# A change to a kernel

A Trainium2 kernel in Tile for eight cores. Each change is traced through the code before it is run; then its result is given, and at the end why.

## The kernel

This version passes the check below.

~~~python
import numpy as np
from concourse import bass, mybir
from concourse.libnrt import PhysicalAddress, get_dma_mask_from_physical, logical_to_physical_core_id
from concourse.masks import make_identity
ACT = mybir.ActivationFunctionType
OP = mybir.AluOpType
AX = mybir.AxisListType
F32 = mybir.dt.float32
BF = mybir.dt.bfloat16
CORES = ("core_a", "core_b", "hbm")
NB = 2
NT = 5
P = 128
def input_shard_spec():
    return {"x": (CORES, None, None, None), "txt": (CORES, None, None)}
def kernel(tc, ins, outs):
    nc = tc.nc
    out = outs[0]
    x, txt = ins["x"], ins["txt"]
    recv = nc.dram_tensor("recv", [8 * NB, NT * P, 256], BF)
    wdr = nc.dram_tensor("wdr", [NB * NT, 16 * P], BF)
    with tc.sbuf_pool(name="const", bufs=1) as cp, tc.sbuf_pool(name="work", bufs=2) as wp, \
            tc.psum_pool(name="ps", bufs=2) as pp:
        early = tc.sbuf_pool(name="early", bufs=1)
        ep = early.__enter__()
        def bank2():
            return pp.tile([P, 2, 512], F32, tag="s", name="s")
        def acc():
            return pp.tile([P, 512], F32, tag="acc", name="acc")
        def tbank(shape, dt=BF):
            return pp.tile(shape, dt, tag="t", name="t")
        xs = {}
        for b in range(NB):
            for t in range(4):
                xs[b, t] = ep.tile([P, 1024], BF, name=f"x{b}{t}")
        txts = cp.tile([P, NB, 256], BF, name="txts")
        ws_n = ep.tile([P, 2, 256], BF, name="ws_n")
        wbc = ep.tile([P, 1024], BF, name="wbc")
        wn = {n: ep.tile([P, 2, 256], BF, name=f"w{n}n") for n in "qkvo"}
        def load_x(b, t):
            nc.sync.dma_start(out=xs[b, t][:], in_=x[b, t * P:(t + 1) * P, :, :].rearrange("p i d -> p (i d)"))
        nc.sync.dma_start(out=ws_n[:], in_=ins["L0_tok_weighted_sum"][:, :].rearrange("(h p) i -> p h i", p=P))
        nc.scalar.dma_start(out=wbc[:], in_=ins["L0_tok_weight"][:, :].rearrange("o d -> (o d)").partition_broadcast(P))
        load_x(0, 0)
        nc.scalar.dma_start(out=txts[:], in_=txt[:, :, :].rearrange("b p c -> p b c"))
        load_x(0, 1)
        for n in "vo":
            nc.scalar.dma_start(out=wn[n][:], in_=ins[f"L0_attn_W{n}"][:, :].rearrange("(h p) i -> p h i", p=P))
        load_x(0, 2)
        for n in "qk":
            nc.scalar.dma_start(out=wn[n][:], in_=ins[f"L0_attn_W{n}"][:, :].rearrange("(h p) i -> p h i", p=P))
        load_x(0, 3)
        bv = cp.tile([P, 2], BF, name="bv")
        nc.gpsimd.dma_start(out=bv[:], in_=ins["L0_attn_bv"][:].rearrange("(h p) -> p h", p=P))
        bo = cp.tile([P, 256], BF, name="bo")
        nc.gpsimd.dma_start(out=bo[:], in_=ins["L0_attn_bo"][:].partition_broadcast(P))
        bqk = cp.tile([P, 2, 4], BF, name="bqk")
        bqkf = cp.tile([P, 2, 4], F32, name="bqkf")
        nc.gpsimd.memset(bqk[:], 0.0)
        for j in range(4):
            nc.gpsimd.memset(bqk[32 * j:32 * j + 32, 1, :], 1.0)
        for n in range(2):
            src = ins["L0_attn_b" + "qk"[n]][:].rearrange("(g j d) -> j d g", j=4, d=16)
            for j in range(4):
                nc.gpsimd.dma_start(out=bqk[32 * j:32 * j + 16, n, :], in_=src[j])
        nc.gpsimd.tensor_copy(bqkf[:], bqk[:])
        sim = cp.tile([P, 2, 16], BF, name="sim")
        nc.gpsimd.dma_start(out=sim[:], in_=ins["L0_ffn_sim_matrix"][:, :].rearrange("(p h) e -> p h e", p=P))
        gt = cp.tile([P, 16], BF, name="gt")
        nc.gpsimd.dma_start(out=gt[:], in_=ins["L0_ffn_gates"][:].partition_broadcast(P))
        wq, wk, wv = (cp.tile([P, 16, 2, 128], BF, name=f"moe_{n}") for n in "qkv")
        wo = cp.tile([P, 16, 256], BF, name="moe_o")
        for t in range(4):
            load_x(1, t)
        for n, w in (("q", wq), ("k", wk), ("v", wv)):
            nc.sync.dma_start(out=w[:], in_=ins[f"L0_ffn_{n}_proj"][:, :, :].rearrange("e (p h) c -> p e h c", p=P))
        nc.sync.dma_start(out=wo[:], in_=ins["L0_ffn_o_proj"][:, :, :].rearrange("e h c -> h e c"))
        ident = cp.tile([P, P], BF, name="ident")
        make_identity(nc, ident[:])
        onesf = cp.tile([P, P], F32, name="onesf")
        nc.vector.memset(onesf[:], 1.0)
        mj = cp.tile([P, 4], F32, name="mj")
        nc.vector.memset(mj[:], 0.0)
        for j in range(4):
            nc.vector.memset(mj[32 * j:32 * j + 32, j:j + 1], 1.0)
        mhalf = cp.tile([P, 16], F32, name="mhalf")
        nc.gpsimd.memset(mhalf[:], -0.5)
        io16 = cp.tile([P, 16], F32, name="io16")
        nc.gpsimd.iota(io16[:], pattern=[[1, 16]], base=0, channel_multiplier=0, allow_small_or_imprecise_dtypes=True)
        def transposed(src, dst_view, eng):
            ps = tbank([P, 2, 2, P])
            for ch in range(2):
                for oh in range(2):
                    nc.tensor.transpose(ps[:, ch, oh, :], src[:, oh, ch * P:(ch + 1) * P], ident[:])
            eng(dst_view, ps)
        wc = ep.tile([P, 2, 4, 256], BF, name="wc")
        wsT = ep.tile([P, 2, 256], BF, name="wsT")
        transposed(ws_n, wsT, lambda d, ps: nc.vector.tensor_copy(d[:], ps[:].rearrange("p a b c -> p a (b c)")))
        wbv = wbc[:].rearrange("p (o d) -> p d o", d=4)
        for ih in range(2):
            for d in range(4):
                nc.vector.tensor_mul(wc[:, ih, d, :], wsT[:, ih, :], wbv[:, d, :])
        wqkT = []
        for n in "qk":
            w = cp.tile([P, 2, 16, 32], BF, name=f"w{n}T")
            nc.gpsimd.memset(w[:], 0.0)
            for ch in range(2):
                pass
            ps = tbank([P, 2, 2, P])
            for ch in range(2):
                for oh in range(2):
                    nc.tensor.transpose(ps[:, ch, oh, :], wn[n][:, oh, ch * P:(ch + 1) * P], ident[:])
            for ch in range(2):
                nc.scalar.copy(w[:, ch, :, 0:16], ps[:, ch, :, :].rearrange("p a (h d) -> p (a h) d", d=16))
            wqkT.append(w)
        wvT = cp.tile([P, 2, 256], BF, name="wvT")
        woT = cp.tile([P, 2, 256], BF, name="woT")
        transposed(wn["v"], wvT, lambda d, ps: nc.scalar.copy(d[:], ps[:].rearrange("p a b c -> p a (b c)")))
        transposed(wn["o"], woT, lambda d, ps: nc.scalar.copy(d[:], ps[:].rearrange("p a b c -> p a (b c)")))
        b2 = cp.tile([P, 256], F32, name="b2")
        ps = acc()
        for ch in range(2):
            nc.tensor.matmul(ps[:, 0:256], lhsT=bv[:, ch:ch + 1].to_broadcast([P, P]), rhs=woT[:, ch, :], start=ch == 0, stop=ch == 1)
        nc.vector.tensor_add(b2[:], ps[:, 0:256], bo[:])
        simf = cp.tile([P, 2, 16], F32, name="simf")
        sn = cp.tile([P, 2, 16], BF, name="sn")
        snn = cp.tile([P, 16], F32, name="snn")
        sig = cp.tile([P, 16], F32, name="sig")
        nc.vector.tensor_mul(simf[:], sim[:], sim[:])
        ps = tbank([P, 16], F32)
        for ch in range(2):
            nc.tensor.matmul(ps[:], lhsT=onesf[:], rhs=simf[:, ch, :], start=ch == 0, stop=ch == 1)
        nc.vector.tensor_copy(snn[:], ps[:])
        nc.vector.tensor_scalar(snn[:], snn[:], 1e-24, None, op0=OP.max)
        nc.gpsimd.tensor_tensor(snn[:], snn[:], mhalf[:], op=OP.pow)
        nc.vector.tensor_mul(sn[:], sim[:], snn[:].unsqueeze(1).to_broadcast([P, 2, 16]))
        nc.scalar.activation(sig[:], gt[:], ACT.Tanh, scale=0.5)
        nc.vector.tensor_scalar(sig[:], sig[:], 0.5, 0.5, op0=OP.mult, op1=OP.add)
        hb = cp.tile([P, NB, NT, 256], F32, name="hb")
        xn1T = cp.tile([P, NB, 2, NT * P], BF, name="xn1T")
        kT = cp.tile([P, NB, 4, NT * P], BF, name="kT")
        qT = cp.tile([P, NB, 4, NT * P], BF, name="qT")
        v = cp.tile([P, NB, NT, 16, 17], BF, name="v")
        nc.gpsimd.memset(v[:], 1.0)
        neg = cp.tile([P, P], F32, name="neg")
        nc.gpsimd.memset(neg[:], 0.0)
        nc.gpsimd.affine_select(out=neg[:], in_=neg[:], compare_op=OP.is_ge, fill=-1e30, base=0, pattern=[[-1, P]], channel_multiplier=1)
        fq = cp.tile([P, NB, NT * P], BF, name="fq")
        fk = cp.tile([P, NB, NT * P], BF, name="fk")
        fv = cp.tile([P, NB, NT, P], BF, name="fv")
        outs_sb = cp.tile([P, NB, NT, 256], BF, name="outs_sb")
        def norm_tile(src, dst, norm=False):
            st = wp.tile([P, 6], F32, name="st", bufs=4)
            mv = wp.tile([P, 2], F32, name="mv", bufs=4)
            va = wp.tile([P, 2], F32, name="va", bufs=4)
            rs = wp.tile([P, 2], F32, name="rs", bufs=4)
            nc.vector.bn_stats(st[:], src)
            nc.vector.bn_aggr(mv[:], st[:])
            n = 1 + norm
            nc.vector.tensor_scalar(va[:, 0:1], mv[:, 1:2], 1e-5, None, op0=OP.add)
            if norm:
                nc.vector.tensor_scalar(va[:, 1:2], mv[:, 1:2], 256.0, 1e-36, op0=OP.mult, op1=OP.max)
            nc.gpsimd.tensor_tensor(rs[:, 0:n], va[:, 0:n], mhalf[:, 0:n], op=OP.pow)
            nc.vector.tensor_scalar(dst, src, mv[:, 0:1], rs[:, 0:1], op0=OP.subtract, op1=OP.mult)
            if norm:
                rn = wp.tile([P, 1], F32, name="rn", bufs=4)
                nc.vector.tensor_scalar(rn[:], rs[:, 1:2], va[:, 0:1], rs[:, 0:1], op0=OP.mult, op1=OP.mult)
                nc.vector.tensor_scalar(rn[:], rn[:], 1e12, None, op0=OP.min)
                return rn
        def tokenize(b, t):
            if True:
                if t < 4:
                    pt = tbank([P, 8, P])
                    xv = xs[b, t][:].rearrange("p (h i d) -> p h d i", h=2, d=4)
                    for ih in range(2):
                        for d in range(4):
                            nc.tensor.transpose(pt[:, ih * 4 + d, :], xv[:, ih, d, :], ident[:])
                    xT = ep.tile([P, 8, P], BF, name="xT", bufs=3)
                    nc.scalar.copy(xT[:, 0:4, :], pt[:, 0:4, :])
                    nc.vector.tensor_copy(xT[:, 4:8, :], pt[:, 4:8, :])
                    ph = acc()
                    for k in range(8):
                        nc.tensor.matmul(ph[:, 0:256], lhsT=xT[:, k, :], rhs=wc[:, k // 4, k % 4, :], start=k == 0, stop=k == 7)
                    h = ph[:, 0:256]
                else:
                    h = txts[:, b, :]
                nc.vector.tensor_add(hb[:, b, t, :], h, b2[:])
                xn = wp.tile([P, 256], BF, name="xn1")
                norm_tile(h, xn[:])
                pt = tbank([P, 2, P])
                for ch in range(2):
                    nc.tensor.transpose(pt[:, ch, :], xn[:, ch * P:(ch + 1) * P], ident[:])
                nc.scalar.copy(xn1T[:, b, :, t * P:(t + 1) * P], pt[:])
        def qkv(b):
            for n in range(2):
                for g in range(4):
                    ps = bank2()
                    pf = ps[:].rearrange("p a c -> p (a c)")
                    for lo, hi in ((0, 512), (512, 640)):
                        for ch in range(2):
                            nc.tensor.matmul(pf[:, lo:hi], lhsT=wqkT[n][:, ch, 4 * g:4 * g + 4, :].rearrange("p a c -> p (a c)"),
                                             rhs=xn1T[:, b, ch, lo:hi], start=ch == 0, stop=ch == 1)
                    nc.scalar.activation((qT, kT)[n][:, b, g, :], pf[:, 0:640], ACT.Identity, bias=bqkf[:, n, g:g + 1])
            for t in range(NT):
                ps = acc()
                for ch in range(2):
                    nc.tensor.matmul(ps[:, 0:256], lhsT=xn1T[:, b, ch, t * P:(t + 1) * P], rhs=wvT[:, ch, :], start=ch == 0, stop=ch == 1)
                nc.vector.tensor_copy(v[:, b, t, :, 0:16], ps[:, 0:256].rearrange("p (h d) -> p h d", d=16))
        def guard(b):
            ab = wp.tile([P, 2, 4], F32, name="ab")
            for n in range(2):
                nc.vector.tensor_reduce(ab[:, n, :], (qT, kT)[n][:, b, :, :], axis=AX.X, op=OP.max, apply_absolute_value=True)
            nc.vector.tensor_mul(ab[:, 0, :], ab[:, 0, :], ab[:, 1, :])
            hd = wp.tile([P, 4, 4], F32, name="hd")
            nc.vector.tensor_mul(hd[:], ab[:, 0, :].unsqueeze(2).to_broadcast([P, 4, 4]), mj[:].unsqueeze(1).to_broadcast([P, 4, 4]))
            ps = tbank([P, 16], F32)
            nc.tensor.matmul(ps[:], lhsT=onesf[:], rhs=hd[:].rearrange("p a b -> p (a b)"), start=True, stop=True)
            bd = wp.tile([P, 1], F32, name="bd")
            nc.vector.tensor_reduce(bd[:], ps[:], axis=AX.X, op=OP.max)
            fl = wp.tile([P, 1], mybir.dt.int32, name="fl")
            nc.vector.tensor_scalar(fl[:], bd[:], 300.0, None, op0=OP.is_le)
            safe = nc.values_load(fl[0:1, 0:1], engines=[mybir.EngineType.PE, mybir.EngineType.DVE], min_val=0, max_val=1)
            with tc.If(safe < 1):
                for qt in range(NT):
                    nk = (qt + 1) * P
                    mx = wp.tile([P, 4, 4, 32], BF, name="mx", bufs=1)
                    nc.vector.memset(mx[:], 0.0)
                    for h in range(16):
                        g, j = h // 4, h % 4
                        qh = wp.tile([P, P], BF, name="qh")
                        nc.vector.tensor_scalar(qh[:], qT[:, b, g, qt * P:nk], mj[:, j:j + 1], None, op0=OP.mult)
                        ps = bank2()
                        pf = ps[:].rearrange("p a c -> p (a c)")
                        for lo, hi in ((0, min(nk, 512)), (512, nk)):
                            if lo < hi:
                                nc.tensor.matmul(pf[:, lo:hi], lhsT=qh[:], rhs=kT[:, b, g, lo:hi], start=True, stop=True)
                        nc.vector.tensor_add(pf[:, nk - P:nk], pf[:, nk - P:nk], neg[:])
                        nc.vector.tensor_reduce(mx[:, g, j, 16:17], pf[:, 0:nk], axis=AX.X, op=OP.max, negate=True)
                    pt = tbank([P, 4, P])
                    for g in range(4):
                        nc.tensor.transpose(pt[:, g, :], mx[:, g, :, :].rearrange("p a c -> p (a c)"), ident[:])
                    nc.vector.tensor_add(qT[:, b, :, qt * P:nk], qT[:, b, :, qt * P:nk], pt[:])
        def attn(b, qt):
            pT = [wp.tile([P, qt + 1, 2, 4, P], BF, name="pT", tag="pT", bufs=3) for _ in range(2)]
            qz = wp.tile([P, 4, 4, P], BF, name="qz", bufs=3)
            for j in range(4):
                nc.vector.tensor_scalar(qz[:, :, j, :], qT[:, b, :, qt * P:(qt + 1) * P], mj[:, j:j + 1], None, op0=OP.mult)
            for kt in reversed(range(qt + 1)):
                for gp in range(2):
                    ps = bank2()
                    for gg in range(2):
                        g = 2 * gp + gg
                        nc.tensor.matmul(ps[:, gg, :], lhsT=kT[:, b, g, kt * P:(kt + 1) * P], rhs=qz[:, g, :, :], start=True, stop=True)
                    dst = pT[gp][:, kt, :, :, :].rearrange("p g j q -> p (g j q)")
                    nc.scalar.activation(dst, ps[:].rearrange("p a c -> p (a c)"), ACT.Exp, scale=0.25)
                    if kt == qt:
                        nc.gpsimd.affine_select(out=dst, in_=dst, compare_op=OP.is_ge, fill=0.0, base=0,
                                                pattern=[[0, 8], [1, P]], channel_multiplier=-1)
            po = acc()
            pv = po[:, 0:272].rearrange("p (h d) -> p h d", d=17)
            for h in range(16):
                for kt in range(qt + 1):
                    nc.tensor.matmul(pv[:, h, :], lhsT=pT[h // 8][:, kt, h // 4 % 2, h % 4, :], rhs=v[:, b, kt, h, :], start=kt == 0, stop=kt == qt)
            rc = wp.tile([P, 16, 1], F32, name="rc")
            nc.vector.reciprocal(rc[:], pv[:, :, 16:17])
            at = wp.tile([P, 256], BF, name="at")
            nc.vector.tensor_mul(at[:].rearrange("p (h d) -> p h d", d=16), pv[:, :, 0:16], rc[:].to_broadcast([P, 16, 16]))
            pt = tbank([P, 2, P])
            for ch in range(2):
                nc.tensor.transpose(pt[:, ch, :], at[:, ch * P:(ch + 1) * P], ident[:])
            aT = wp.tile([P, 2, P], BF, name="aT")
            nc.vector.tensor_copy(aT[:], pt[:])
            ph = acc()
            for ch in range(2):
                nc.tensor.matmul(ph[:, 0:256], lhsT=aT[:, ch, :], rhs=woT[:, ch, :], start=ch == 0, stop=ch == 1)
            nc.vector.tensor_add(hb[:, b, qt, :], ph[:, 0:256], hb[:, b, qt, :])
        wb = {}
        def route(b, t):
            xn = wp.tile([P, 256], BF, name="xn2")
            n2 = norm_tile(hb[:, b, t, :], xn[:], norm=True)
            pt = tbank([P, 2, P])
            xv = xn[:].rearrange("p (c h) -> p h c", h=2)
            for ch in range(2):
                nc.tensor.transpose(pt[:, ch, :], xv[:, ch, :], ident[:])
            xT = wp.tile([P, 2, P], BF, name="xn2T")
            nc.vector.tensor_copy(xT[:], pt[:])
            pl = tbank([P, 16], F32)
            for ch in range(2):
                nc.tensor.matmul(pl[:], lhsT=xT[:, ch, :], rhs=sn[:, ch, :], start=ch == 0, stop=ch == 1)
            lg = wp.tile([P, 16], F32, name="lg")
            nc.vector.scalar_tensor_tensor(lg[:], in0=pl[:], scalar=n2[:], in1=sig[:], op0=OP.mult, op1=OP.subtract)
            m8 = wp.tile([P, 8], F32, name="m8")
            i8 = wp.tile([P, 8], mybir.dt.uint32, name="i8")
            nc.vector.max_with_indices(m8[:], i8[:], lg[:])
            ie = wp.tile([P, 2], F32, name="ie")
            nc.vector.tensor_copy(ie[:], i8[:, 0:2])
            fb = wp.tile([P, 16], F32, name="fb")
            f2 = wp.tile([P, 16], F32, name="f2")
            nc.vector.tensor_scalar(f2[:], io16[:], ie[:, 1:2], None, op0=OP.is_equal)
            nc.vector.scalar_tensor_tensor(fb[:], in0=io16[:], scalar=ie[:, 0:1], in1=f2[:], op0=OP.is_equal, op1=OP.add)
            ia = wp.tile([P, 1], F32, name="ia")
            nc.vector.tensor_scalar(ia[:], m8[:, 0:1], 0.0, None, op0=OP.is_le)
            mk = wp.tile([P, 16], F32, name="mk")
            nc.vector.tensor_scalar(mk[:], lg[:], 0.0, None, op0=OP.is_gt)
            nc.vector.scalar_tensor_tensor(mk[:], in0=fb[:], scalar=ia[:], in1=mk[:], op0=OP.mult, op1=OP.add)
            gm = wp.tile([P, 1], F32, name="gm")
            nc.vector.tensor_scalar(gm[:], m8[:, 0:1], 0.0, -1.0, op0=OP.max, op1=OP.mult)
            nc.vector.tensor_scalar(lg[:], lg[:], 0.0, None, op0=OP.max)
            nc.scalar.activation(lg[:], lg[:], ACT.Exp, bias=gm[:])
            ws = wp.tile([P, 1], F32, name="ws")
            we = wp.tile([P, 16], F32, name="we")
            nc.vector.scalar_tensor_tensor(we[:], in0=lg[:], scalar=1.0, in1=mk[:], op0=OP.mult, op1=OP.mult, accum_out=ws[:])
            nc.vector.reciprocal(ws[:], ws[:])
            wbf = wp.tile([P, 16], BF, name="wbf")
            nc.vector.tensor_scalar(wbf[:], we[:], ws[:], None, op0=OP.mult)
            pw = tbank([16, P])
            nc.tensor.transpose(pw[:], wbf[:], ident[:])
            wt = wp.tile([16, P], BF, name="wt")
            nc.vector.tensor_copy(wt[:], pw[:])
            i = b * NT + t
            nc.sync.dma_start(out=wdr[i, :].rearrange("(e t) -> e t", e=16), in_=wt[:])
            w = wb[b, t] = lp.tile([P, 16, P], BF, name="wb", bufs=7)
            nc.sync.dma_start(out=w[:].rearrange("p e t -> p (e t)"), in_=wdr[i, :].partition_broadcast(P))
            return xT
        def moe(b, t, xT):
            w = wb[b, t]
            xw = []
            for i in range(4):
                xw.append(wp.tile([P, 4, 2, P], BF, name="xw", bufs=5))
                nc.vector.tensor_mul(xw[i][:], xT[:].unsqueeze(1).to_broadcast([P, 4, 2, P]), w[:, 4 * i:4 * i + 4, :].unsqueeze(2).to_broadcast([P, 4, 2, P]))
            for n, wt in enumerate((wq, wk, wv)):
                ps = acc()
                for i in range(32):
                    a, m = wt[:, i // 2, i % 2, :], xw[i // 8][:, i // 2 % 4, i % 2, :]
                    if n == 2:
                        a, m = m, a
                    nc.tensor.matmul(ps[:, 0:P], lhsT=a, rhs=m, start=i == 0, stop=i == 31)
                dst = fv[:, b, t, :] if n == 2 else (fq, fk)[n][:, b, t * P:(t + 1) * P]
                nc.vector.tensor_copy(dst, ps[:, 0:P])
        sc = float(1.0 / np.sqrt(128.0))
        def ffn(b, t):
            ps = bank2()
            pf = ps[:].rearrange("p a c -> p (a c)")
            for lo, hi in ((0, 512), (512, 640)):
                nc.tensor.matmul(pf[:, lo:hi], lhsT=fq[:, b, t * P:(t + 1) * P], rhs=fk[:, b, lo:hi], start=True, stop=True)
            m = wp.tile([P, 1], F32, name="fm")
            nc.vector.tensor_reduce(m[:], pf[:, 0:640], axis=AX.X, op=OP.max)
            nc.vector.tensor_scalar(m[:], m[:], -sc, None, op0=OP.mult)
            pr = wp.tile([P, 640], BF, name="pr")
            rsum = wp.tile([P, 1], F32, name="rsum")
            nc.scalar.activation(pr[:], pf[:, 0:640], ACT.Exp, scale=sc, bias=m[:], accum_out=rsum[:])
            nc.vector.reciprocal(rsum[:], rsum[:])
            pt = tbank([P, NT, P])
            for kt in range(NT):
                nc.tensor.transpose(pt[:, kt, :], pr[:, kt * P:(kt + 1) * P], ident[:])
            pT = wp.tile([P, NT, P], BF, name="fpT")
            nc.vector.tensor_copy(pT[:], pt[:])
            po = acc()
            for kt in range(NT):
                nc.tensor.matmul(po[:, 0:P], lhsT=fv[:, b, kt, :], rhs=pT[:, kt, :], start=kt == 0, stop=kt == NT - 1)
            oT = wp.tile([P, P], BF, name="oT")
            nc.vector.tensor_copy(oT[:], po[:, 0:P])
            ow = lp.tile([P, 16, P], BF, name="ow", bufs=1)
            nc.vector.tensor_mul(ow[:], oT[:].unsqueeze(1).to_broadcast([P, 16, P]), wb[b, t][:])
            pe = acc()
            for e in range(16):
                nc.tensor.matmul(pe[:, 0:256], lhsT=ow[:, e, :], rhs=wo[:, e, :], start=e == 0, stop=e == 15)
            nc.vector.scalar_tensor_tensor(outs_sb[:, b, t, :], in0=pe[:, 0:256], scalar=rsum[:], in1=hb[:, b, t, :], op0=OP.mult, op1=OP.add)
            nc.sync.dma_start(out=out[b, t * P:(t + 1) * P, :], in_=outs_sb[:, b, t, :])
        def routes(arm, r):
            base = arm.logical - arm.logical % 8
            dst = logical_to_physical_core_id(base, arm.node_id_4)
            mask = get_dma_mask_from_physical(logical_to_physical_core_id(base + r, arm.node_id_4), dst)
            return [i for i in range(16) if mask >> i & 1][:4], PhysicalAddress.from_phys(dst, node_id=arm.node_id_4)
        def send(c, s, b, t0, t1):
            for arm in tc.SwitchCoreId([mybir.EngineType.Pool], n=128):
                r = arm.logical % 8
                if r:
                    eng, pa = routes(arm, r)
                    c.remote_dma(recv[r * NB + b, t0 * P:t1 * P, :].rearrange("(t p) c -> p t c", p=P),
                                 outs_sb[:, b, t0:t1, :], remote_sem=c.sems[s], pid=pa.pnc, routing_id=pa.rid,
                                 dma_engine_mask=sum(1 << i for i in eng))
                elif s == 0:
                    c.wait_entry_barrier(synchronizes=[recv[:, :, :]])
        def collect(c, s, b, t0, t1):
            for arm in tc.SwitchCoreId([mybir.EngineType.Pool, mybir.EngineType.SP], n=128):
                if arm.logical % 8 == 0:
                    c.wait_inc(c.sems[s], sum(len(routes(arm, r)[0]) for r in range(1, 8)), acquire=[recv[:, :, :]])
                    tok = slice(t0 * P, t1 * P)
                    nc.sync.dma_start(out=out[:, :, :].rearrange("(r b) t c -> r b t c", b=NB)[1:8, b, tok, :],
                                      in_=recv[:, :, :].rearrange("(r b) t c -> r b t c", b=NB)[1:8, b, tok, :])
        for t in range(NT):
            tokenize(0, t)
        qkv(0)
        for t in range(NT):
            tokenize(1, t)
        qkv(1)
        early.__exit__(None, None, None)
        late = tc.sbuf_pool(name="late", bufs=1, reuse_waits="tile")
        lp = late.__enter__()
        with tc.collective(replica_groups=[list(range(8))], sems=3, shared_outs=[recv[:, :, :]]) as c:
            guard(0)
            for t in range(NT):
                attn(0, t)
                moe(0, t, route(0, t))
            guard(1)
            for t in range(NT):
                attn(1, t)
                xT = route(1, t)
                ffn(0, t)
                moe(1, t, xT)
            send(c, 0, 0, 0, NT)
            for t in range(NT):
                ffn(1, t)
                if t == 2:
                    send(c, 1, 1, 0, 3)
                    collect(c, 0, 0, 0, NT)
            send(c, 2, 1, 3, NT)
            collect(c, 1, 1, 0, 3)
            collect(c, 2, 1, 3, NT)
        late.__exit__(None, None, None)
~~~

## The check

Each version is built for the chip and then run in the instruction-level simulator with its race detector on. The run must end, and the outputs must be finite and agree with the reference within bounds. A version can fail by a data race, a semaphore race, a deadlock, NaN or inf, wrong values, a read of memory that it has not written, or a refusal by the build. The simulator fills memory that was never written with NaN and refuses most reads of bytes that still belong to an earlier tile. Tile gives a tile its slot at its first write; tiles of one tag take their slots in the order in which the code first writes them, while other ready work may be reordered; a deadlock over slots is found when the kernel is built. The race detector takes semaphore waits and drains, with what follows from them, as order. Queue order serves between TensorE's matmuls and transposes, except in the row-tile case below; on another engine it does not order a compute instruction's write after an earlier compute instruction's read, whatever the distance. It also counts as data races, when nothing orders them, two engines on one PSUM bank and 32-partition quadrant, reads included; two matmuls from different row tiles of one tiling mode into one bank and quadrant; and two Pool instructions in which different Q7 cores both read or both write the same 16 partitions, the cores being counted from each operand's start partition. A wait on an engine's compute instruction covers its earlier compute instructions. Most reads of SBUF or PSUM bytes last written under another tensor's name are refused, padding included.

## Change 1, to the kernel above

~~~diff
--- before.py
+++ after.py
@@ -21,62 +21,59 @@
     wdr = nc.dram_tensor("wdr", [NB * NT, 16 * P], BF)
     with tc.sbuf_pool(name="const", bufs=1) as cp, tc.sbuf_pool(name="work", bufs=2) as wp, \
             tc.psum_pool(name="ps", bufs=2) as pp:
-        early = tc.sbuf_pool(name="early", bufs=1)
-        ep = early.__enter__()
+        def two_k(name):
+            return wp.tile([P, 1024], BF, name=name, tag="pT", bufs=16)
+        def four_k(name):
+            return wp.tile([P, 2048], BF, name=name, tag="wb", bufs=7)
         def bank2():
             return pp.tile([P, 2, 512], F32, tag="s", name="s")
         def acc():
             return pp.tile([P, 512], F32, tag="acc", name="acc")
         def tbank(shape, dt=BF):
             return pp.tile(shape, dt, tag="t", name="t")
-        xs = {}
-        for b in range(NB):
-            for t in range(4):
-                xs[b, t] = ep.tile([P, 1024], BF, name=f"x{b}{t}")
+        xs = {(b, t): two_k(f"x{b}{t}") for b in range(NB) for t in range(4)}
         txts = cp.tile([P, NB, 256], BF, name="txts")
-        ws_n = ep.tile([P, 2, 256], BF, name="ws_n")
-        wbc = ep.tile([P, 1024], BF, name="wbc")
-        wn = {n: ep.tile([P, 2, 256], BF, name=f"w{n}n") for n in "qkvo"}
+        stage = four_k("stage")
+        ws_n = stage[:, 0:512].rearrange("p (h i) -> p h i", h=2)
+        wbc = stage[:, 512:1536]
+        wnat = four_k("wnat")
+        wn = {n: wnat[:, 512 * i:512 * i + 512].rearrange("p (h i) -> p h i", h=2) for i, n in enumerate("qkvo")}
         def load_x(b, t):
             nc.sync.dma_start(out=xs[b, t][:], in_=x[b, t * P:(t + 1) * P, :, :].rearrange("p i d -> p (i d)"))
-        nc.sync.dma_start(out=ws_n[:], in_=ins["L0_tok_weighted_sum"][:, :].rearrange("(h p) i -> p h i", p=P))
-        nc.scalar.dma_start(out=wbc[:], in_=ins["L0_tok_weight"][:, :].rearrange("o d -> (o d)").partition_broadcast(P))
+        def load_w(n):
+            nc.scalar.dma_start(out=wn[n], in_=ins[f"L0_attn_W{n}"][:, :].rearrange("(h p) i -> p h i", p=P))
+        ident = cp.tile([P, P], BF, name="ident")
+        make_identity(nc, ident[:])
+        nc.sync.dma_start(out=ws_n, in_=ins["L0_tok_weighted_sum"][:, :].rearrange("(h p) i -> p h i", p=P))
+        nc.scalar.dma_start(out=wbc, in_=ins["L0_tok_weight"][:, :].rearrange("o d -> (o d)").partition_broadcast(P))
         load_x(0, 0)
+        load_w("o")
+        load_x(0, 1)
+        bv = cp.tile([P, 2], BF, name="bv")
+        nc.scalar.dma_start(out=bv[:], in_=ins["L0_attn_bv"][:].rearrange("(h p) -> p h", p=P))
+        bo = cp.tile([P, 256], BF, name="bo")
+        nc.scalar.dma_start(out=bo[:], in_=ins["L0_attn_bo"][:].partition_broadcast(P))
+        load_x(0, 2)
         nc.scalar.dma_start(out=txts[:], in_=txt[:, :, :].rearrange("b p c -> p b c"))
-        load_x(0, 1)
-        for n in "vo":
-            nc.scalar.dma_start(out=wn[n][:], in_=ins[f"L0_attn_W{n}"][:, :].rearrange("(h p) i -> p h i", p=P))
-        load_x(0, 2)
-        for n in "qk":
-            nc.scalar.dma_start(out=wn[n][:], in_=ins[f"L0_attn_W{n}"][:, :].rearrange("(h p) i -> p h i", p=P))
         load_x(0, 3)
-        bv = cp.tile([P, 2], BF, name="bv")
-        nc.gpsimd.dma_start(out=bv[:], in_=ins["L0_attn_bv"][:].rearrange("(h p) -> p h", p=P))
-        bo = cp.tile([P, 256], BF, name="bo")
-        nc.gpsimd.dma_start(out=bo[:], in_=ins["L0_attn_bo"][:].partition_broadcast(P))
-        bqk = cp.tile([P, 2, 4], BF, name="bqk")
-        bqkf = cp.tile([P, 2, 4], F32, name="bqkf")
-        nc.gpsimd.memset(bqk[:], 0.0)
-        for j in range(4):
-            nc.gpsimd.memset(bqk[32 * j:32 * j + 32, 1, :], 1.0)
+        for n in "qkv":
+            load_w(n)
+        brow = wp.tile([P, 8, P], BF, name="brow", tag="xw", bufs=5)[0:1, :, :].rearrange("p a c -> p (a c)").rearrange("p (n h d) -> p n h d", n=2, d=32)
+        nc.vector.memset(brow[:, 0, :, :], 0.0)
+        nc.vector.memset(brow[:, 1, :, :], 1.0)
         for n in range(2):
-            src = ins["L0_attn_b" + "qk"[n]][:].rearrange("(g j d) -> j d g", j=4, d=16)
-            for j in range(4):
-                nc.gpsimd.dma_start(out=bqk[32 * j:32 * j + 16, n, :], in_=src[j])
-        nc.gpsimd.tensor_copy(bqkf[:], bqk[:])
+            nc.sync.dma_start(out=brow[:, n, :, 0:16], in_=ins["L0_attn_b" + "qk"[n]][:].rearrange("(o h d) -> o h d", o=1, d=16))
+        for t in range(4):
+            load_x(1, t)
         sim = cp.tile([P, 2, 16], BF, name="sim")
-        nc.gpsimd.dma_start(out=sim[:], in_=ins["L0_ffn_sim_matrix"][:, :].rearrange("(p h) e -> p h e", p=P))
+        nc.sync.dma_start(out=sim[:], in_=ins["L0_ffn_sim_matrix"][:, :].rearrange("(p h) e -> p h e", p=P))
         gt = cp.tile([P, 16], BF, name="gt")
-        nc.gpsimd.dma_start(out=gt[:], in_=ins["L0_ffn_gates"][:].partition_broadcast(P))
+        nc.sync.dma_start(out=gt[:], in_=ins["L0_ffn_gates"][:].partition_broadcast(P))
         wq, wk, wv = (cp.tile([P, 16, 2, 128], BF, name=f"moe_{n}") for n in "qkv")
         wo = cp.tile([P, 16, 256], BF, name="moe_o")
-        for t in range(4):
-            load_x(1, t)
         for n, w in (("q", wq), ("k", wk), ("v", wv)):
             nc.sync.dma_start(out=w[:], in_=ins[f"L0_ffn_{n}_proj"][:, :, :].rearrange("e (p h) c -> p e h c", p=P))
         nc.sync.dma_start(out=wo[:], in_=ins["L0_ffn_o_proj"][:, :, :].rearrange("e h c -> h e c"))
-        ident = cp.tile([P, P], BF, name="ident")
-        make_identity(nc, ident[:])
         onesf = cp.tile([P, P], F32, name="onesf")
         nc.vector.memset(onesf[:], 1.0)
         mj = cp.tile([P, 4], F32, name="mj")
@@ -93,10 +90,10 @@
                 for oh in range(2):
                     nc.tensor.transpose(ps[:, ch, oh, :], src[:, oh, ch * P:(ch + 1) * P], ident[:])
             eng(dst_view, ps)
-        wc = ep.tile([P, 2, 4, 256], BF, name="wc")
-        wsT = ep.tile([P, 2, 256], BF, name="wsT")
+        wc = four_k("wc")[:].rearrange("p (a d o) -> p a d o", a=2, d=4)
+        wsT = cp.tile([P, 2, 256], BF, name="wsT")
         transposed(ws_n, wsT, lambda d, ps: nc.vector.tensor_copy(d[:], ps[:].rearrange("p a b c -> p a (b c)")))
-        wbv = wbc[:].rearrange("p (o d) -> p d o", d=4)
+        wbv = wbc.rearrange("p (o d) -> p d o", d=4)
         for ih in range(2):
             for d in range(4):
                 nc.vector.tensor_mul(wc[:, ih, d, :], wsT[:, ih, :], wbv[:, d, :])
@@ -104,8 +101,6 @@
         for n in "qk":
             w = cp.tile([P, 2, 16, 32], BF, name=f"w{n}T")
             nc.gpsimd.memset(w[:], 0.0)
-            for ch in range(2):
-                pass
             ps = tbank([P, 2, 2, P])
             for ch in range(2):
                 for oh in range(2):
@@ -117,6 +112,13 @@
         woT = cp.tile([P, 2, 256], BF, name="woT")
         transposed(wn["v"], wvT, lambda d, ps: nc.scalar.copy(d[:], ps[:].rearrange("p a b c -> p a (b c)")))
         transposed(wn["o"], woT, lambda d, ps: nc.scalar.copy(d[:], ps[:].rearrange("p a b c -> p a (b c)")))
+        bqkf = cp.tile([P, 2, 4], F32, name="bqkf")
+        ps = tbank([P, 8], F32)
+        for n in range(2):
+            for g in range(4):
+                nc.tensor.matmul(ps[:, 4 * n + g:4 * n + g + 1], lhsT=brow[0:1, n, 4 * g:4 * g + 4, :].rearrange("p a c -> p (a c)"),
+                                 rhs=brow[0:1, 1, 0, 31:32], start=True, stop=True)
+        nc.vector.tensor_copy(bqkf[:].rearrange("p a b -> p (a b)"), ps[:])
         b2 = cp.tile([P, 256], F32, name="b2")
         ps = acc()
         for ch in range(2):
@@ -138,8 +140,8 @@
         nc.vector.tensor_scalar(sig[:], sig[:], 0.5, 0.5, op0=OP.mult, op1=OP.add)
         hb = cp.tile([P, NB, NT, 256], F32, name="hb")
         xn1T = cp.tile([P, NB, 2, NT * P], BF, name="xn1T")
-        kT = cp.tile([P, NB, 4, NT * P], BF, name="kT")
-        qT = cp.tile([P, NB, 4, NT * P], BF, name="qT")
+        qkT = cp.tile([P, NB, 2, 4, NT * P], BF, name="qkT")
+        qT, kT = (qkT[:, :, n, :, :] for n in range(2))
         v = cp.tile([P, NB, NT, 16, 17], BF, name="v")
         nc.gpsimd.memset(v[:], 1.0)
         neg = cp.tile([P, P], F32, name="neg")
@@ -167,6 +169,7 @@
                 nc.vector.tensor_scalar(rn[:], rs[:, 1:2], va[:, 0:1], rs[:, 0:1], op0=OP.mult, op1=OP.mult)
                 nc.vector.tensor_scalar(rn[:], rn[:], 1e12, None, op0=OP.min)
                 return rn
+        xn1 = {}
         def tokenize(b, t):
             if True:
                 if t < 4:
@@ -175,7 +178,7 @@
                     for ih in range(2):
                         for d in range(4):
                             nc.tensor.transpose(pt[:, ih * 4 + d, :], xv[:, ih, d, :], ident[:])
-                    xT = ep.tile([P, 8, P], BF, name="xT", bufs=3)
+                    xT = wp.tile([P, 8, P], BF, name="xT", tag="xw", bufs=5)
                     nc.scalar.copy(xT[:, 0:4, :], pt[:, 0:4, :])
                     nc.vector.tensor_copy(xT[:, 4:8, :], pt[:, 4:8, :])
                     ph = acc()
@@ -184,13 +187,15 @@
                     h = ph[:, 0:256]
                 else:
                     h = txts[:, b, :]
+                xn = xn1[b, t] = wp.tile([P, 256], BF, name="xn1", bufs=3)
+                norm_tile(h, xn[:])
                 nc.vector.tensor_add(hb[:, b, t, :], h, b2[:])
-                xn = wp.tile([P, 256], BF, name="xn1")
-                norm_tile(h, xn[:])
-                pt = tbank([P, 2, P])
-                for ch in range(2):
-                    nc.tensor.transpose(pt[:, ch, :], xn[:, ch * P:(ch + 1) * P], ident[:])
-                nc.scalar.copy(xn1T[:, b, :, t * P:(t + 1) * P], pt[:])
+        def tokenize2(b, t):
+            xn = xn1.pop((b, t))
+            pt = tbank([P, 2, P])
+            for ch in range(2):
+                nc.tensor.transpose(pt[:, ch, :], xn[:, ch * P:(ch + 1) * P], ident[:])
+            nc.scalar.copy(xn1T[:, b, :, t * P:(t + 1) * P], pt[:])
         def qkv(b):
             for n in range(2):
                 for g in range(4):
@@ -208,8 +213,14 @@
                 nc.vector.tensor_copy(v[:, b, t, :, 0:16], ps[:, 0:256].rearrange("p (h d) -> p h d", d=16))
         def guard(b):
             ab = wp.tile([P, 2, 4], F32, name="ab")
-            for n in range(2):
-                nc.vector.tensor_reduce(ab[:, n, :], (qT, kT)[n][:, b, :, :], axis=AX.X, op=OP.max, apply_absolute_value=True)
+            for k in range(2):
+                tr = wp.tile([P, 4, 320], BF, name="tr", tag="ow", bufs=2)
+                src, n = qkT[:, b, k, :, :], 640
+                while n > 160:
+                    n //= 2
+                    nc.gpsimd.tensor_tensor(tr[:, :, 0:n], src[:, :, 0:n], src[:, :, n:2 * n], op=OP.abs_max)
+                    src = tr
+                nc.vector.tensor_reduce(ab[:, k, :], tr[:, :, 0:n], axis=AX.X, op=OP.max, apply_absolute_value=True)
             nc.vector.tensor_mul(ab[:, 0, :], ab[:, 0, :], ab[:, 1, :])
             hd = wp.tile([P, 4, 4], F32, name="hd")
             nc.vector.tensor_mul(hd[:], ab[:, 0, :].unsqueeze(2).to_broadcast([P, 4, 4]), mj[:].unsqueeze(1).to_broadcast([P, 4, 4]))
@@ -241,7 +252,7 @@
                         nc.tensor.transpose(pt[:, g, :], mx[:, g, :, :].rearrange("p a c -> p (a c)"), ident[:])
                     nc.vector.tensor_add(qT[:, b, :, qt * P:nk], qT[:, b, :, qt * P:nk], pt[:])
         def attn(b, qt):
-            pT = [wp.tile([P, qt + 1, 2, 4, P], BF, name="pT", tag="pT", bufs=3) for _ in range(2)]
+            pT = {}
             qz = wp.tile([P, 4, 4, P], BF, name="qz", bufs=3)
             for j in range(4):
                 nc.vector.tensor_scalar(qz[:, :, j, :], qT[:, b, :, qt * P:(qt + 1) * P], mj[:, j:j + 1], None, op0=OP.mult)
@@ -251,7 +262,8 @@
                     for gg in range(2):
                         g = 2 * gp + gg
                         nc.tensor.matmul(ps[:, gg, :], lhsT=kT[:, b, g, kt * P:(kt + 1) * P], rhs=qz[:, g, :, :], start=True, stop=True)
-                    dst = pT[gp][:, kt, :, :, :].rearrange("p g j q -> p (g j q)")
+                    dst = two_k("pT")[:]
+                    pT[gp, kt] = dst.rearrange("p (g j q) -> p g j q", g=2, j=4)
                     nc.scalar.activation(dst, ps[:].rearrange("p a c -> p (a c)"), ACT.Exp, scale=0.25)
                     if kt == qt:
                         nc.gpsimd.affine_select(out=dst, in_=dst, compare_op=OP.is_ge, fill=0.0, base=0,
@@ -260,7 +272,7 @@
             pv = po[:, 0:272].rearrange("p (h d) -> p h d", d=17)
             for h in range(16):
                 for kt in range(qt + 1):
-                    nc.tensor.matmul(pv[:, h, :], lhsT=pT[h // 8][:, kt, h // 4 % 2, h % 4, :], rhs=v[:, b, kt, h, :], start=kt == 0, stop=kt == qt)
+                    nc.tensor.matmul(pv[:, h, :], lhsT=pT[h // 8, kt][:, h // 4 % 2, h % 4, :], rhs=v[:, b, kt, h, :], start=kt == 0, stop=kt == qt)
             rc = wp.tile([P, 16, 1], F32, name="rc")
             nc.vector.reciprocal(rc[:], pv[:, :, 16:17])
             at = wp.tile([P, 256], BF, name="at")
@@ -269,7 +281,7 @@
             for ch in range(2):
                 nc.tensor.transpose(pt[:, ch, :], at[:, ch * P:(ch + 1) * P], ident[:])
             aT = wp.tile([P, 2, P], BF, name="aT")
-            nc.vector.tensor_copy(aT[:], pt[:])
+            nc.scalar.copy(aT[:], pt[:])
             ph = acc()
             for ch in range(2):
                 nc.tensor.matmul(ph[:, 0:256], lhsT=aT[:, ch, :], rhs=woT[:, ch, :], start=ch == 0, stop=ch == 1)
@@ -282,7 +294,7 @@
             xv = xn[:].rearrange("p (c h) -> p h c", h=2)
             for ch in range(2):
                 nc.tensor.transpose(pt[:, ch, :], xv[:, ch, :], ident[:])
-            xT = wp.tile([P, 2, P], BF, name="xn2T")
+            xT = wp.tile([P, 2, P], BF, name="xn2T", bufs=7)
             nc.vector.tensor_copy(xT[:], pt[:])
             pl = tbank([P, 16], F32)
             for ch in range(2):
@@ -319,8 +331,8 @@
             nc.vector.tensor_copy(wt[:], pw[:])
             i = b * NT + t
             nc.sync.dma_start(out=wdr[i, :].rearrange("(e t) -> e t", e=16), in_=wt[:])
-            w = wb[b, t] = lp.tile([P, 16, P], BF, name="wb", bufs=7)
-            nc.sync.dma_start(out=w[:].rearrange("p e t -> p (e t)"), in_=wdr[i, :].partition_broadcast(P))
+            w = wb[b, t] = four_k("wb")[:].rearrange("p (e t) -> p e t", e=16)
+            nc.sync.dma_start(out=w.rearrange("p e t -> p (e t)"), in_=wdr[i, :].partition_broadcast(P))
             return xT
         def moe(b, t, xT):
             w = wb[b, t]
@@ -336,7 +348,7 @@
                         a, m = m, a
                     nc.tensor.matmul(ps[:, 0:P], lhsT=a, rhs=m, start=i == 0, stop=i == 31)
                 dst = fv[:, b, t, :] if n == 2 else (fq, fk)[n][:, b, t * P:(t + 1) * P]
-                nc.vector.tensor_copy(dst, ps[:, 0:P])
+                nc.scalar.copy(dst, ps[:, 0:P])
         sc = float(1.0 / np.sqrt(128.0))
         def ffn(b, t):
             ps = bank2()
@@ -360,8 +372,8 @@
                 nc.tensor.matmul(po[:, 0:P], lhsT=fv[:, b, kt, :], rhs=pT[:, kt, :], start=kt == 0, stop=kt == NT - 1)
             oT = wp.tile([P, P], BF, name="oT")
             nc.vector.tensor_copy(oT[:], po[:, 0:P])
-            ow = lp.tile([P, 16, P], BF, name="ow", bufs=1)
-            nc.vector.tensor_mul(ow[:], oT[:].unsqueeze(1).to_broadcast([P, 16, P]), wb[b, t][:])
+            ow = wp.tile([P, 16, P], BF, name="ow", bufs=2)
+            nc.vector.tensor_mul(ow[:], oT[:].unsqueeze(1).to_broadcast([P, 16, P]), wb[b, t])
             pe = acc()
             for e in range(16):
                 nc.tensor.matmul(pe[:, 0:256], lhsT=ow[:, e, :], rhs=wo[:, e, :], start=e == 0, stop=e == 15)
@@ -389,27 +401,34 @@
                     tok = slice(t0 * P, t1 * P)
                     nc.sync.dma_start(out=out[:, :, :].rearrange("(r b) t c -> r b t c", b=NB)[1:8, b, tok, :],
                                       in_=recv[:, :, :].rearrange("(r b) t c -> r b t c", b=NB)[1:8, b, tok, :])
-        for t in range(NT):
-            tokenize(0, t)
-        qkv(0)
-        for t in range(NT):
-            tokenize(1, t)
-        qkv(1)
-        early.__exit__(None, None, None)
-        late = tc.sbuf_pool(name="late", bufs=1, reuse_waits="tile")
-        lp = late.__enter__()
+        def tok(b):
+            order = [4, 0, 1, 2, 3]
+            for i, t in enumerate(order):
+                tokenize(b, t)
+                if i:
+                    tokenize2(b, order[i - 1])
+            tokenize2(b, order[-1])
+        tok(0)
         with tc.collective(replica_groups=[list(range(8))], sems=3, shared_outs=[recv[:, :, :]]) as c:
+            qkv(0)
             guard(0)
+            xT = {}
             for t in range(NT):
                 attn(0, t)
-                moe(0, t, route(0, t))
+                xT[0, t] = route(0, t)
+                if t == 1:
+                    tok(1)
+            qkv(1)
             guard(1)
             for t in range(NT):
+                moe(0, t, xT[0, t])
+            for t in range(NT):
                 attn(1, t)
-                xT = route(1, t)
                 ffn(0, t)
-                moe(1, t, xT)
+                xT[1, t] = route(1, t)
             send(c, 0, 0, 0, NT)
+            for t in range(NT):
+                moe(1, t, xT[1, t])
             for t in range(NT):
                 ffn(1, t)
                 if t == 2:
@@ -418,4 +437,3 @@
             send(c, 2, 1, 3, NT)
             collect(c, 1, 1, 0, 3)
             collect(c, 2, 1, 3, NT)
-        late.__exit__(None, None, None)
~~~

### Trace

1. Hunks in order.
- Pool `early` goes; `two_k` (tag "pT", 16 slots) and `four_k` (tag "wb", 7 slots) replace it. `xs`, `stage` (`ws_n`, `wbc`) and `wnat` (four weights) live there.
- Loads are reordered; small loads leave the Pool queue for sync/scalar. `bqk` becomes a one-partition `brow` in tag "xw".
- `wc` moves to tag "wb", `wsT` to `cp`. `bqkf` comes from eight K=1 matmuls.
- `qT`, `kT` become views of `qkT`.
- `tokenize` is split; `xn1` gets 3 buffers and tokenize's `xT` goes to tag "xw".
- `guard` folds on GpSimd with `tr` in tag "ow".
- `attn` takes one 2 KiB tile per (gp, kt); `aT` and the `moe` results go through ScalarE.
- `xn2T` gets 7 buffers, `ow` 2; `wb` comes from `four_k`.
- The main order changes: `tok(1)` after `route(0,1)`, all `moe(0)` after `guard(1)`, `ffn(0,t)` before `route(1,t)`, `moe(1)` after the first send.

2. Staging views. `ws_n = stage[:, 0:512]` and `wbc = stage[:, 512:1536]` are disjoint; columns 1536 to 2047 are neither written nor read. `wnat` has q 0:512, k 512:1024, v 1024:1536, o 1536:2048, each with its own `load_w`. Transposes read only those ranges under the same tile. Every byte read has its DMA, and Tile makes the waits.

3. Do the moved DMAs stay legal? The skill says a cast needs GpSimd. The moved loads go into BF tiles, as `x` and the weights do through sync and scalar. The dtypes of the bias inputs are not printed; a single input set whose `x` and weights load uncast into BF points to bf16 throughout. `bv` with `"(h p) -> p h"` is 256 two-byte runs, slow but far below 65,535 per engine. Nothing printed makes these illegal.

4. Bias values. `brow` is [1, 2, 16, 32]: 2·16·32 = 1024 elements, the tile's row. Row 0 is memset to 0, row 1 to 1, then the DMA covers d 0:16. The rhs `brow[0:1, 1, 0, 31:32]` lies outside 0:16, so it is 1.0. For (n, g) output partition p is `brow[n, 4g + p//32, p%32]`: bias for p%32 < 16, else 0 for q and 1 for k. The old code wrote partition 32j+d, column g from `(g j d)`: the same head 4g+j. Does `start=True` on eight matmuls of one bank lose earlier columns? The skill's PSUM page says `first_mm` clears bits and not data, and no column accumulates twice. All have the same row tile, on one engine. The DVE copy reads exactly eight written columns.

5. Tag "pT", 16 slots of 2048 B. Eight `xs` take eight. `attn(0,0)` needs 2, `attn(0,1)` 4: 14 used. `tok(1)` comes next and ends reads of `x1*`; `tok(0)` ended those of `x0*`. `attn(0,2)` needs 6: two free slots and four from `x0*` or already finished tiles. The largest, qt=4, needs 10 together. Nobody waits for a release that stands later in the code; no cycle.

6. Tag "wb", 7 slots. First writes: stage, wnat, wc, then wb(0,0) to wb(0,3): seven. wb(0,4) takes stage's slot, whose last reader is the `wc` multiply. wb(1,0) takes wnat's; wb(1,1) takes wc's, finished by `tok(1)` at t=1 of the first loop. wb(1,2) needs wb(0,0): last read in `ffn(0,0)`, two trips earlier. wb(1,3) needs `ffn(0,1)`, wb(1,4) needs `ffn(0,2)`; both precede. Had `ffn(0)` come after all routes this would bind; here it closes.

7. Other tags. `xn2T` with 7: five of batch 0, then (1,0), (1,1); (1,2) needs (0,0), released by `moe(0,0)` before the loop. "xw": brow ends at the bias matmuls; later each tokenize with t < 4 takes one and each `moe` four of five. `xn1`: with order 4,0,1,2,3, two are alive when `tokenize2` reads the older. "ow": both `tr` tiles are reduced before `ffn` writes `ow`. PSUM stays 4 + 2 + 2 = 8 banks; tbank [P,8,P] bf16 is 2 KiB. In `tok`, each "t" tile is drained by a copy independent of later tiles.

8. `guard`. n runs 640, 320, 160. The first Pool op folds columns 0:320 with 320:640; the second writes `tr[:, :, 0:160]` from 0:160 and 160:320. The output equals in0 exactly and does not touch in1, so each element is read at its own position. The loop stops at n=160, and the reduce covers 0:160, all written. Absolute maxima do not round in bf16. Operands are in SBUF and start at partition 0, so each Q7 core keeps its partitions. The in-order dependency between the folds goes through Tile's semaphores. The Trainium skill does not list `abs_max` for this engine; `pow` already runs there as a tensor_tensor, and nothing printed excludes it.

9. Views and moved engines. `qkT[:, :, n, :, :]` keeps [P, NB, 4, 640], so the indices of the remaining `qT` and `kT` uses in `qkv`, `guard` and `attn` are unchanged. `nc.scalar.copy` reads PSUM and writes SBUF, legal for ScalarE. `pT[h // 8, kt][:, h // 4 % 2, h % 4, :]` names heads in the order of g = 2gp+gg, j. In `tokenize`, swapping `norm_tile` and the `hb` addition leaves two reads of `h`.

10. Order of data. `ffn(0,t)` needs all `fk`, `fv` of batch 0: the `moe(0)` loop stands before. `ffn(1,t)` follows all `moe(1)`. `send(c,0,...)` follows all `ffn(0)`. `sems`, `wait_inc` counts and recv regions are untouched. The inner `tok = slice(...)` is local to `collect`, so it does not rebind `tok(b)`. No `lp` or `ep` remains.

11. Space in bytes. `cp`: MoE weights 32768, qkT 20480, hb 10240, v 5440, xn1T 5120, outs_sb 5120, fq/fk/fv 7680, wqT/wkT 4096, wvT/woT 2048, txts, wsT and b2 3072, bo, onesf and neg 1536, ident 256, small tiles about 640: 98,496. `wp`: pT 32768, wb 28672, qz 12288, xw 10240, ow 8192, pr and fpT 5120, xn2T 3584, xn1 1536, at, aT, xn2 3072, mx, qh, oT 2048, statistics and routing tiles about 2816: 110,336. Sum 208,832 against about 208 KiB (224 − 16 KiB), with small tiles taken at 32 B granularity. It fits by about 4 KiB; a coarser padding would use the margin up.

12. Weighing. No race, unwritten read or slot cycle emerged. The riskiest new access is the reuse of `wc`'s and wb(0,·)'s slots, closed by `tok(1)` at `t == 1` and by `ffn(0, t)` standing before `route(1, t)`. What remains is the narrow space margin and the builder's acceptance of `abs_max` on Pool. The forecast is a pass.

Verdict before the run: it passes the check (chance of passing: 79 in 100).

### Result

The version was refused by the build.

~~~text
AssertionError: tensor_tensor on nc.gpsimd: abs_max with in0 dt.bfloat16, in1 dt.bfloat16 and out dt.bfloat16 has no Pool-engine datapath: with a floating-point out the Pool engine runs only pow, or add, subtract and mult on floating-point inputs (neuron-cc: NCC_IBIR766 "the Pool engine only supports pow/add/subtract/mult for float TensorTensor", or NCC_IXCG966 / NCC_IXCG083 when in0 is a 32- or 64-bit integer); use nc.vector.tensor_tensor
~~~

## Trying a fix

The message refuses a Pool `tensor_tensor` with `abs_max`, both inputs and the output bfloat16: with a floating-point output the Pool engine takes only `pow`, or add, subtract and mult. The change added that call in `guard`, on `nc.gpsimd`. It reads the bf16 `qkT` view, then the bf16 `tr`, at n=320 and n=160, for k=0 and k=1. The old `guard` had one full-width Vector reduce per operand. The Pool `pow` calls on F32 tiles are on the permitted list, so they excuse no other operation, and no other printed Pool `tensor_tensor` uses one outside it. The repair has to supply an engine that runs `abs_max` on bf16. The message names `nc.vector.tensor_tensor`. Moving only that call keeps the fold, the `tr` tiles and the 160-column reduce.

~~~diff
--- before.py
+++ after.py
@@ -219,5 +219,5 @@
                 while n > 160:
                     n //= 2
-                    nc.gpsimd.tensor_tensor(tr[:, :, 0:n], src[:, :, 0:n], src[:, :, n:2 * n], op=OP.abs_max)
+                    nc.vector.tensor_tensor(tr[:, :, 0:n], src[:, :, 0:n], src[:, :, n:2 * n], op=OP.abs_max)
                     src = tr
                 nc.vector.tensor_reduce(ab[:, k, :], tr[:, :, 0:n], axis=AX.X, op=OP.max, apply_absolute_value=True)
~~~

Vector runs the fold with both SBUF inputs starting at partition 0. The second fold writes exactly over its first input, and Tile supplies the waits. Values, tile sizes and slots stay as they were. The build stopped at this call, so it may have hidden later faults: the narrow SBUF margin of about 4 KiB, the one-partition bias matmuls and the slot reuse in "wb". The recount of those holds, so a pass is the likelier end. Chance of passing: 77 in 100.

The patched version stopped with an error in the simulator.

~~~text
concourse.bass_interp.WorkerFailure: Worker process crashed during simulation: 1 (exit code 1), 2 (exit code 1), 3 (exit code 1), 4 (exit code 1), 5 (exit code 1), 6 (exit code 1), 7 (exit code 1), 8 (exit code 1)
Worker 1 raised NotImplementedError: DVE TensorTensor wait:S[Activation_88]>=20 out=[dt.bfloat16@tr_490_set:[[1280, 128], [1, 1280]]] in=[dt.bfloat16@qkT_247_set:[[10240, 128], [640, 4], [1, 320]], dt.bfloat16@qkT_247_set+320:[[10240, 128], [640, 4], [1, 320]]] op=AluOpType.abs_max  update:S[DVE_88]++1 layer=timed_kernel: abs_max has no VectorE implementation on trn2 (neuron-cc rejects it); use GpSimd
(The other workers' errors are in this exception's `raised`, and on stderr.)
~~~

### A second try, on top of the first

The Pool refusal is gone and the build went through, but the first try's cure fell short: it took the message's advice on the engine, and on Vector the same operation has no trn2 implementation. The new message shows the first fold for k=0: input `qkT` and `qkT` +320, output `tr`, four groups of 320 columns, `op=AluOpType.abs_max`. The second fold uses the same operation. So neither engine can run this bf16 `abs_max` fold, and its lines are themselves the fault. A repair has to supply the absolute maximum over 640 columns by operations that run. A max-and-min pair would fold 2(320+160) columns and then reduce twice 160; one Vector reduce with `apply_absolute_value`, as before the change, reads 640 and is exact. The `qkT` layout stays.

~~~diff
--- before.py
+++ after.py
@@ -215,11 +215,5 @@
             ab = wp.tile([P, 2, 4], F32, name="ab")
             for k in range(2):
-                tr = wp.tile([P, 4, 320], BF, name="tr", tag="ow", bufs=2)
-                src, n = qkT[:, b, k, :, :], 640
-                while n > 160:
-                    n //= 2
-                    nc.vector.tensor_tensor(tr[:, :, 0:n], src[:, :, 0:n], src[:, :, n:2 * n], op=OP.abs_max)
-                    src = tr
-                nc.vector.tensor_reduce(ab[:, k, :], tr[:, :, 0:n], axis=AX.X, op=OP.max, apply_absolute_value=True)
+                nc.vector.tensor_reduce(ab[:, k, :], qkT[:, b, k, :, :], axis=AX.X, op=OP.max, apply_absolute_value=True)
             nc.vector.tensor_mul(ab[:, 0, :], ab[:, 0, :], ab[:, 1, :])
             hd = wp.tile([P, 4, 4], F32, name="hd")
~~~

The reduce is the one that the passing kernel ran, now on a view of `qkT`, and no `abs_max` is left. Tag "ow" keeps two 4096-byte slots, so no space is added and one slot dependency goes. The build has already accepted the space and the slots. Still open, among others, is the run after `guard(0)`: a race or wrong values in the reordered attention, MoE and sends. The trace found none, so a pass is likely. Chance of passing: 85 in 100.

The patched version passed the check.

The run confirms that the patched version builds, ends without a reported race and gives values within the bounds; it was not run on a chip. The patch cures the fault, since the refused operation is no longer issued on either engine. It gives up one part of the change, the fold and its share of work on GpSimd. The rest passed only together, so no single hunk is proven. The printed code shows no other `abs_max` to mend.

## Why change 1 failed

The rule comes from the first message: a Pool tensor_tensor with a floating-point output runs only pow, or add, subtract and mult on floating-point inputs. The second message gives VectorE's rule: on trn2 it has no `abs_max` for a tensor_tensor. Before the change `guard` was protected because it took the absolute value as an option of a VectorE reduce whose operation is `OP.max`. No program is built from the failing version.

The trace in hindsight. Step 8 reached the deciding line and closed it wrongly. It argued that "`pow` already runs there as a tensor_tensor, and nothing printed excludes it". One admitted operation does not admit another: the existing `nc.gpsimd.tensor_tensor(rs[:, 0:n], va[:, 0:n], mhalf[:, 0:n], op=OP.pow)` shows only `pow`.

Visible beforehand: the fold is the only GpSimd tensor_tensor with an operation other than `pow`, and its operands are bfloat16. Step 12 did name acceptance of `abs_max` on Pool as open, yet ranked slot reuse as the riskiest access. The patched version keeps that slot reuse and passes.

Step 7's statement that both `tr` tiles are reduced before `ffn` writes `ow` holds for the failing version, since `ffn(0, 0)` follows `guard(1)` in the code. The patched version has no `tr`.

To carry over. When a change moves work to a GpSimd tensor_tensor with a floating-point output, check the operation itself against pow, or add, subtract and mult on floating-point inputs; an existing `pow` there does not vouch for `abs_max`. A message that names another engine does not vouch for the operation there either.
